# A change to a kernel

A Trainium2 kernel in Tile. Each change is traced through the code before it is run; then its result is given, and at the end why.

## The inputs

From the reference program:

~~~python
kernel_name = 'mk_xattn_seq_d1_seqx_r2_d3dc25'
_drawn_inputs = setup_inputs
def setup_inputs(seed: int=0):
    np.random.seed(seed)
    _w = jnp.asarray
    def _rec_inputs():
        import jax
        import jax.numpy as jnp
        _rk = jax.random.key(seed)
        x = -0.0003929 + 0.9999 * jax.random.normal(jax.random.fold_in(_rk, 1), (8, 512, 1024), jnp.float32)
        _lenS = 512 - jax.random.randint(jax.random.fold_in(_rk, 7), (8,), 0, max(1, 512 // 4) + 1, jnp.int32)
        _lenS2 = 512 - jax.random.randint(jax.random.fold_in(_rk, 8), (8,), 0, max(1, 512 // 4) + 1, jnp.int32)
        _ctx_2048P = jax.random.normal(jax.random.fold_in(_rk, 11), (8, 16, 1024), jnp.float32)
        _ctx_2048c = jax.random.dirichlet(jax.random.fold_in(_rk, 511), 0.3 * jnp.ones((16,), jnp.float32), (8, 512))
        _ctx_2048t = jnp.einsum('bsk,bkd->bsd', _ctx_2048c, _ctx_2048P)
        _ctx_2048t = _ctx_2048t * jax.lax.rsqrt(jnp.mean(jnp.square(_ctx_2048t)) + 1e-12) * 0.953939
        ctx_2048 = 2.81802e-05 + 1.00001 * (_ctx_2048t + 0.3 * jax.random.normal(jax.random.fold_in(_rk, 611), (8, 512, 1024), jnp.float32))
        return (x, ctx_2048)
    x, ctx_2048 = _rec_inputs()
    def _L0_xattn_setup():
        import jax, jax.numpy as jnp
        import numpy as np
        B, C1, C2, N = (8, 512, 512, 1024)
        D = C2 // 8
        key = jax.random.key(seed)
        ks = jax.random.split(key, 8)
        s1 = 1.0 / np.sqrt(C1)
        s2 = 1.0 / np.sqrt(C2)
        return {'x1': jax.random.normal(ks[0], (B, C1, N), jnp.float32), 'x2': jax.random.normal(ks[1], (B, C2, N), jnp.float32), 'Wq': jax.random.uniform(ks[2], (D, C1), jnp.float32, -s1, s1), 'bq': jax.random.uniform(ks[3], (D,), jnp.float32, -s1, s1), 'Wk': jax.random.uniform(ks[4], (D, C2), jnp.float32, -s2, s2), 'bk': jax.random.uniform(ks[5], (D,), jnp.float32, -s2, s2), 'Wv': jax.random.uniform(ks[6], (C1, C2), jnp.float32, -s2, s2), 'bv': jax.random.uniform(ks[7], (C1,), jnp.float32, -s2, s2)}
    _L0_xattn_all = _L0_xattn_setup()
    _L0_xattn_in = {k: v for k, v in _L0_xattn_all.items() if k in ('Wq', 'bq', 'Wk', 'bk', 'Wv', 'bv')}
    del _L0_xattn_all
    return {'x': x, 'ctx_2048': ctx_2048, 'L0_xattn_Wq': _L0_xattn_in['Wq'], 'L0_xattn_bq': _L0_xattn_in['bq'], 'L0_xattn_Wk': _L0_xattn_in['Wk'], 'L0_xattn_bk': _L0_xattn_in['bk'], 'L0_xattn_Wv': _L0_xattn_in['Wv'], 'L0_xattn_bv': _L0_xattn_in['bv']}
def setup_inputs(seed=0):
    import zlib
    import numpy as np
    out = dict(_drawn_inputs(seed))
    spreads = {}
    factors = {'L0_xattn_bq': 2.746, 'L0_xattn_bk': 8.0}
    for name, (base, spread) in spreads.items():
        noise = np.random.default_rng([zlib.crc32(name.encode()), seed]).standard_normal(out[name].shape)
        drawn = base * np.exp(spread * noise) if base else spread * noise
        out[name] = jnp.asarray(drawn.astype(out[name].dtype))
    for name, factor in factors.items():
        out[name] = (out[name] * factor).astype(out[name].dtype)
    return out
~~~

## The kernel

This version passes the check below. Parts that the changes do not touch are left out, as marked.

~~~python
from contextlib import ExitStack
import concourse.bass as bass
import concourse.tile as tile
from concourse import mybir
from concourse.bass import ts
from concourse.bass_isa import ReduceOp
from concourse._compat import with_exitstack
F32 = mybir.dt.float32
AF = mybir.ActivationFunctionType
ALU = mybir.AluOpType
@with_exitstack
def kernel_body(
    ctx: ExitStack,
    tc: tile.TileContext,
    x1: bass.AP,
    x2: bass.AP,
    x2T: bass.AP,
    x1h: bass.AP,
    x2h: bass.AP,
    wqk: bass.AP,
    wvT: bass.AP,
    out: bass.AP,
):
    nc = tc.nc
    P = 128
    B, C, N = x1.shape
    D = 64
    CT = C // P
    H = 512
    MH = N // P // 2
    WARM = 7
    lo, hi = slice(0, D), slice(D, 2 * D)
    const = ctx.enter_context(tc.tile_pool(name="const", bufs=1))
    sb = ctx.enter_context(tc.tile_pool(name="sb", bufs=1))
    dram = ctx.enter_context(
        tc.tile_pool(name="dram", bufs=2, space=bass.MemoryType.DRAM)
    )
    ps_s = ctx.enter_context(
        tc.tile_pool(name="ps_s", bufs=4, space=bass.MemoryType.PSUM)
    )
    ps_a = ctx.enter_context(
        tc.tile_pool(name="ps_a", bufs=1, space=bass.MemoryType.PSUM)
    )
    wqk_sb = const.tile([P, 2, wqk.shape[2]], F32, name="wqk_sb")
# ... lines 45 to 47 left out
    w = {
        k: const.tile([P, 2, C // 2], F32, name=f"w_{k}")
        for k in ("11", "12", "21", "22", "S1", "S2", "S4")
    }
    def load_values():
        for r in range(2):
            for k in range(2):
                nc.sync.dma_start(w[f"{r + 1}{k + 1}"], wvT[r, k])
    def left_sums(a, *ks):
        for k in ks:
            if k == "S3":
                nc.vector.tensor_tensor(a["21"], a["11"], a["21"], ALU.subtract)
                a["S3"] = a["21"]
            elif k == "S4":
                nc.vector.tensor_tensor(a[k], a["12"], a["S2"], ALU.subtract)
            else:
                x, y = {"S1": ("21", "22"), "S2": ("11", "S1")}[k]
                nc.vector.tensor_tensor(a[k], a[x], a[y], ALU.subtract)
    def value_sums(*ks):
        for k in ks:
            out, x, y, op = {
                "S1": ("S1", "21", "22", ALU.add),
                "S2": ("S2", "S1", "11", ALU.subtract),
                "S3": ("21", "11", "21", ALU.subtract),
                "S4": ("S4", "12", "S2", ALU.subtract),
            }[k]
            nc.vector.tensor_tensor(w[out], w[x], w[y], op)
        w["S3"] = w["21"]
    class Batch:
        def __init__(self, b):
            self.b = b
            self.a, self.e, self.t, self.y, self.o = {}, {}, {}, {}, {}
            self.mx, self.top, self.den, self.few, self.rden, self.row = {}, {}, {}, {}, {}, {}
            self.tmp, self.bank = {}, {}
            self.inner = {}
            self.six = 2 <= b < B - 2
            self.three = 2 <= b < B - 3
            self.one = b >= 1
    def load_x(s, x):
        s.x = sb.tile([P, CT, N], F32, tag="x", name=f"x_{s.b}_{x.tensor.name}")
        for c in range(CT):
            nc.sync.dma_start(s.x[:, c, :], x[s.b, ts(c, P), :])
    def load_a(s, *ks):
        for k in ks:
            s.a[k] = sb.tile(
                [P, MH, C // 2], F32, tag=f"a{k}", name=f"a{k}_{s.b}", bufs=1 + (k[0] == "2")
            )
            nc.sync.dma_start(s.a[k], x2T[s.b, int(k[0]) - 1, int(k[1]) - 1])
    def sum_a(s, *ks):
        for k in ks:
            if k != "S3":
                s.a[k] = sb.tile([P, MH, C // 2], F32, tag=f"a{k}", name=f"a{k}_{s.b}")
        left_sums(s.a, *ks)
    def copied_s4(s):
        s.a["S4"] = sb.tile([P, MH, C // 2], F32, tag="aS4", name=f"aS4_{s.b}")
        nc.scalar.mul(s.a["S4"], s.a["S2"], -1.0)
    def add_s4(s):
        nc.gpsimd.dma_start(s.a["S4"], x2T[s.b, 0, 1], accum_op=ALU.add)
    def begin_s1(s):
        s.a["S1"] = sb.tile([P, MH, C // 2], F32, tag="aS1", name=f"aS1_{s.b}")
        nc.scalar.mul(s.a["S1"], s.a["22"], -1.0)
    def end_s1(s):
        nc.gpsimd.dma_start(s.a["S1"], x2T[s.b, 1, 0], accum_op=ALU.add)
    def negate(s, k):
        if k == "S2":
            s.a[k] = sb.tile([P, MH, C // 2], F32, tag="aS2", name=f"aS2_{s.b}")
        else:
            s.a[k] = s.a["21"]
        nc.scalar.mul(s.a[k], s.a["S1" if k == "S2" else "21"], -1.0)
    def add_11(s, k):
        nc.gpsimd.dma_start(s.a[k], x2T[s.b, 0, 0], accum_op=ALU.add)
    def project(s, nm, w_sb, bank=None):
        if bank:
            ps = ps_a.tile([P, H], F32, tag=bank, name=f"ps_{nm}_{s.b}")
        else:
            ps = ps_s.tile([P, H], F32, tag="s", name=f"ps_{nm}_{s.b}")
# ... lines 124 to 133 left out
    def queries(s, bank=None):
        ps = project(s, "q", wq_sb, bank)
        s.q = sb.tile([P, N], F32, tag="q", name=f"q_{s.b}", bufs=2)
        def evict():
            halves = ((0, lo, hi), (1, hi, lo))
            for h, r, o in halves:
                nc.scalar.activation(
                    s.q[r, ts(h, H)], ps[r, :], AF.Identity, bias=bq_sb[r, :]
                )
            for h, r, o in halves:
                nc.sync.dma_start(s.q[o, ts(h, H)], s.q[r, ts(h, H)])
        return evict
    def keys(s, bank=None):
        ps = project(s, "k", wk_sb, bank)
        s.k = sb.tile([P, H], F32, tag="k", name=f"k_{s.b}")
        nc.scalar.activation(s.k, ps, AF.Identity, bias=bk_sb)
    def scores(s, h, i, bank=None, parts=(slice(0, 512),)):
        if i == 0:
            s.e[h] = sb.tile([P, 2, MH, H], F32, tag=f"e{h}", name=f"e_{s.b}_{h}")
        e = s.e[h]
        name = f"{s.b}_{h}_{i}"
        ps = [
            ps_a.tile([P, H], F32, tag=f"{bank}{g}", name=f"ps_s{bank}{g}_{name}")
            if bank else ps_s.tile([P, H], F32, tag="s", name=f"ps_s{g}_{name}")
            for g in range(2)
        ]
        def score(n):
            for g, r in ((0, lo), (1, hi)):
                nc.tensor.matmul(
                    ps[g][:, n], s.k[r, ts(i, P)], s.q[r, ts(h, H)][:, n], start=True, stop=True
                )
        for n in parts:
            score(n)
        def copy(*halves):
            for g in halves or range(2):
                nc.scalar.copy(e[:, g, i, :], ps[g])
        copy.ps, copy.score = ps, score
        return copy
    def fold(s, h, i, kind, op):
        e = s.e[h]
        if i == 1:
            tag = "r" if (kind, s.b, h) == ("sum", 0, 0) else "fold"
            s.mx[h] = sb.tile([P, 2, H], F32, tag=tag, name=f"{kind}_{s.b}_{h}")
        f = s.mx[h]
        nc.vector.tensor_tensor(f, e[:, :, 0, :] if i == 1 else f, e[:, :, i, :], op)
    def folds(s, h, kind, op, to=MH):
        for i in range(1, to):
            fold(s, h, i, kind, op)
            yield
    def fold_halves(s, h, op):
        f = s.mx[h]
        nc.vector.tensor_tensor(f[:, 0, :], f[:, 0, :], f[:, 1, :], op)
    def highest(s, h, halves=True):
        if halves:
            fold_halves(s, h, ALU.max)
        s.top[h] = sb.tile([P, H], F32, tag="top", name=f"top_{s.b}_{h}", bufs=2)
        nc.gpsimd.partition_all_reduce(s.top[h], s.mx[h][:, 0, :], P, ReduceOp.max)
    def total(s, h):
        fold_halves(s, h, ALU.add)
        reduce_total(s, h)
    def total_0(s):
        s.mx[0] = f = sb.tile([P, 2, H], F32, tag="fold", name=f"sum_{s.b}_0")
        x, y = (s.inner[i, "m"].rearrange("q z k (p f) -> q z k p f", p=D) for i in (1, 2))
        nc.vector.tensor_tensor(f.rearrange("q k (p z f) -> q z k p f", p=D, z=2), x, y, ALU.add)
        fold_halves(s, 0, ALU.add)
        s.den[0] = sb.tile([P, H], F32, tag="den", name=f"den_{s.b}_0", bufs=2)
        nc.gpsimd.partition_all_reduce(s.den[0], f[:, 0, :], P, ReduceOp.add)
        s.few[0] = sb.tile([D, 2, H // P], F32, tag="fews", name=f"fews_{s.b}", bufs=2)
        nc.gpsimd.dma_start(
            s.few[0].rearrange("p z f -> p (z f)"), s.den[0][0:1, :].rearrange("o (p f) -> o p f", p=D)
        )
    def sum_1(s):
        t = s.t["T3"]
        s.mx[1] = sb.tile([P, 2, H], F32, tag="fold", name=f"sum_{s.b}_1")
        nc.vector.tensor_tensor(s.mx[1], t[:, 0:2, :], t[:, 2:4, :], ALU.add)
        fold_halves(s, 1, ALU.add)
    def total_1(s):
        sum_1(s)
        reduce_total(s, 1)
    def reduce_total(s, h):
        s.den[h] = sb.tile([P, H], F32, tag="den", name=f"den_{s.b}_{h}", bufs=2)
        nc.gpsimd.partition_all_reduce(s.den[h], s.mx[h][:, 0, :], P, ReduceOp.add)
        s.few[h] = sb.tile([P, H // P], F32, tag="few", name=f"few_{s.b}_{h}", bufs=2)
        nc.gpsimd.dma_start(
            s.few[h], s.den[h][0:1, :].rearrange("o (p f) -> o p f", p=P)
        )
    def invert(s, h):
        few = s.few[h]
        s.row[h] = row = dram.tile([1, H], F32, tag="row", name=f"row_{s.b}_{h}")
        to = row.rearrange("o (p f) -> (o p) f", p=P)
        if h == 0 and s.b > 1:
            nc.vector.tensor_tensor(few[:, 0, :], few[:, 0, :], few[:, 1, :], ALU.add)
            to = row.rearrange("o (z p f) -> (o p) z f", z=2, p=D)
        nc.vector.reciprocal(few, few)
        nc.gpsimd.dma_start(to, few)
    def spread(s, h):
        s.rden[h] = s.den[h]
        queue = nc.sync if s.b >= B - 2 else nc.gpsimd
        queue.dma_start(s.rden[h], s.row[h].broadcast_to([P, H]))
    def shares(s, h):
        invert(s, h)
        spread(s, h)
    def first_exponentials(s, g, i):
        e = s.e[0][:, g, i, :]
        nc.vector.tensor_tensor(e, e, s.top[0], ALU.subtract)
        nc.scalar.activation(e, e, AF.Exp)
    def lower(s, h, i):
        e = s.e[h][:, :, i, :]
        top = s.top[h].unsqueeze(1).to_broadcast([P, 2, H])
        nc.vector.tensor_tensor(e, e, top, ALU.subtract)
    def lowers(s, h, of, to):
        for i in range(of, to):
            lower(s, h, i)
            yield
    def exponential(s, h, i):
        e = s.e[h][:, :, i, :]
        nc.scalar.activation(e, e, AF.Exp)
    def exponentials(s, h, i):
        lower(s, h, i)
        exponential(s, h, i)
    def right_sums(t, k):
        x, y, op = {
            "T1": ("12", "11", ALU.subtract),
            "T2": ("T1", "22", ALU.add),
            "T3": ("22", "12", ALU.add),
            "T2 of T3": ("T3", "11", ALU.subtract),
        }[k]
        nc.vector.tensor_tensor(t[k[:2]], t[x], t[y], op)
    def open_t(s):
        for n in ("T1", "T2"):
            s.t[n] = sb.tile([P, MH, H], F32, tag=f"e{n}", name=f"e{n}_{s.b}")
        e0, e1 = s.e[0], s.e[1]
        s.t |= {"11": e0[:, 0], "12": e1[:, 0], "21": e0[:, 1], "22": e1[:, 1]}
        s.t["T3"] = s.t["12"]
    def copy_t4(s, parts=(0, 2)):
        if parts[0] == 0:
            s.t["T4"] = sb.tile([P, MH, H], F32, tag="eT4", name=f"eT4_{s.b}")
        t4 = s.t["T4"]
        for i in parts:
            nc.scalar.mul(t4[:, i : i + 2, :], s.t["21"][:, i : i + 2, :], -1.0)
    def add_t4(s):
        t4 = s.t["T4"]
        for i in (0, 2):
            nc.gpsimd.dma_start(t4[:, i : i + 2, :], s.t["T2"][:, i : i + 2, :], accum_op=ALU.add)
    def begin_t1(s):
        for i in (0, 2):
            nc.scalar.mul(s.t["T1"][:, i : i + 2, :], s.t["22"][:, i : i + 2, :], -1.0)
    def end_t1(s):
        for i in (0, 2):
            nc.gpsimd.dma_start(
                s.t["T1"][:, i : i + 2, :], s.t["T2"][:, i : i + 2, :], accum_op=ALU.add
            )
    def sum_t3(s, i):
        t3 = s.t["T3"][:, i : i + 2, :]
        nc.gpsimd.dma_start(t3, s.t["22"][:, i : i + 2, :], accum_op=ALU.add)
    def copy_u6(s, j):
        if j == 0:
            s.tmp[6] = sb.tile([P, 2, H], F32, tag="u6", name=f"uy6_{s.b}")
        nc.scalar.copy(s.tmp[6][:, j, :], s.bank["a", j])
    def copy_u1(s, j):
        if j == 0:
            s.tmp[1] = sb.tile([P, 2, H], F32, tag="y22" if s.six else "yT1", name=f"uy1_{s.b}")
        nc.scalar.copy(s.tmp[1][:, j, :], s.bank["a", j])
    def sum_e(s, *ks):
        order = [(k, i) for i in (0, 2) for k in ks]
        for k, i in order if s.b == 0 else sorted(order):
            right_sums({n: v[:, i : i + 2, :] for n, v in s.t.items()}, k)
    def half_sums(s, part, *ks):
        for k in ks:
            right_sums({n: v[:, part, :] for n, v in s.t.items()}, k)
    def parts_6(s, k0):
        def part(j, k):
            nc.tensor.matmul(
                s.bank["a", j], s.a["S2"][:, k, ts(j, P)], s.t["T2"][:, k, :], start=False, stop=False, skip_group_check=True
            )
# ... lines 309 to 313 left out
        s.tmp[6] = sb.tile([P, 2, H], F32, tag="u6", name=f"uy6_{s.b}")
# ... lines 315 to 318 left out
    def keys_parts(s):
        ps = ps_s.tile([P, H], F32, tag="s", name=f"ps_k_{s.b}")
        s.k = sb.tile([P, H], F32, tag="k", name=f"k_{s.b}")
        def add(*tiles):
            for c in tiles:
                for h, r in ((0, lo), (1, hi)):
                    nc.tensor.matmul(
                        ps[r, :], wk_sb[:, c, :], s.x[:, c, ts(h, H)], start=(c == 0), stop=(c == CT - 1)
                    )
            if c == CT - 1:
                nc.scalar.activation(s.k, ps, AF.Identity, bias=bk_sb)
        return add
    def sum_y(s, k):
        y = s.y
        if k == "T2":
            for n in ("T1", "T2", "T4"):
                y[n] = sb.tile([P, 2, H], F32, tag=f"y{n}", name=f"y{n}_{s.b}")
            nc.vector.tensor_tensor(y["T2"], y["11"], y["T3"], ALU.add)
        else:
            nc.vector.tensor_tensor(y[k], y["22" if k == "T1" else "21"], y["T2"], ALU.subtract)
    def copy_yt4(s):
        nc.scalar.mul(s.y["T4"], s.y["T2"], -1.0)
    HALVES = left, right = slice(0, H // 2), slice(H // 2, H)
    MULT = {
# ... lines 343 to 350 left out
    def o_bank(s, bank):
        return {"a": "c", "c": "a"}[bank] if s.b == B - 1 else bank
    def multiply(s, stage, i, left, right, n_k, hook=None, rows=range(2)):
        ka, kb, bank, opens = MULT[i]
        if stage == "o":
            if i == 2:
                bank, opens = "c" if s.one else "p", False
            if bank != "p":
                bank = o_bank(s, bank)
        for j in rows:
            if opens:
                s.bank[bank, j] = ps_a.tile(
                    [P, H], F32, tag=f"{bank}{j}", name=f"ps_{stage}{bank}{j}_{s.b}_{i}"
                )
            ps = s.bank[bank, j]
            for k in range(n_k):
                nc.tensor.matmul(
                    ps,
                    left[ka][:, k, ts(j, P)],
                    right[kb][:, k, :],
                    start=opens and k == 0,
                    stop=i in (2, 3, 4) and k == n_k - 1,
                    skip_group_check=True,
                )
            if i in (1, 6, 5):
                if j == 0:
                    s.tmp[i] = sb.tile([P, 2, H], F32, tag=f"u{i}", name=f"u{stage}{i}_{s.b}")
                nc.scalar.copy(s.tmp[i][:, j, :], ps)
                if hook and j == 0:
                    hook()
    def multiply_o1(s):
        for j in range(2):
            s.bank["p", j] = ps = ps_s.tile([P, H], F32, tag="s", name=f"ps_o1{j}_{s.b}")
            for k in range(2):
                nc.tensor.matmul(
                    ps, w["11"][:, k, ts(j, P)], s.y["11"][:, k, :], start=k == 0, stop=False, skip_group_check=True
                )
            s.bank["a", j] = a = ps_a.tile([P, H], F32, tag=f"a{j}", name=f"ps_oa{j}_{s.b}_1")
            nc.scalar.copy(a, ps)
    LEFT = (
# ... lines 391 to 395 left out
    def weave(*streams):
        streams = list(streams)
        while streams:
            for stream in list(streams):
                if next(stream, "end") == "end":
                    streams.remove(stream)
    def singly(*operations):
        for operation in operations:
            operation()
            yield
    def in_turn(*streams):
        for stream in streams:
            yield from stream
    LEFT_SUM = (
# ... lines 410 to 414 left out
    def left_stream(s, i, x, tag):
        v = {f"{p + 1}{q + 1}": x[:, ts(q, MH // 2), ts(p, P)] for p in range(2) for q in range(2)}
        sums = sb.tile([P, 4, MH // 2, P], F32, tag=tag, name=f"aI{i}_{s.b}")
        s.inner[i] = v
        for z, (k, x, y, op) in enumerate(LEFT_SUM if i in (1, 2) else LEFT):
            v[k] = sums[:, z]
            nc.vector.tensor_tensor(v[k], v[x], v[y], op)
            yield
    def inner_left(s, i, x, tag):
        weave(left_stream(s, i, x, tag))
    def right_stream(s, i, x, *tags):
        half = x.shape[1] // 2
        v = {f"{q + 1}{r + 1}": x[:, ts(q, half), ts(r, H // 2)] for q in range(2) for r in range(2)}
        last = 4 // len(tags)
        shape = [P, last, half, H // 2]
        sums = [
            sb.tile(shape, F32, tag=t, name=f"eI{i}{t}_{s.b}") if isinstance(t, str) else t for t in tags
        ]
        if i in (1, 2):
            for z, k in enumerate(("T1", "T2", "T4", "T3")):
                v[k] = sums[z // last][:, z % last]
            s.inner[i, "t"], s.inner[i, "m"] = v, sums[-1][:, last - 2 : last]
            for k, x, y, op in (
                ("T3", "22", "12", ALU.add),
                ("T2", "T3", "11", ALU.subtract),
                ("T1", "12", "11", ALU.subtract),
                ("T4", "21", "T2", ALU.subtract),
            ):
                nc.vector.tensor_tensor(v[k], v[x], v[y], op)
                yield
            return
        both, t2, t4 = sums[0][:, 0:2], sums[-1][:, last - 2], sums[-1][:, last - 1]
        part = x.rearrange("p (q k) (r n) -> p q k r n", q=2, r=2)
        nc.vector.tensor_tensor(
            both, part[:, :, :, 1, :], part[:, 0].rearrange("p k r n -> p r k n"), ALU.subtract
        )
        s.inner[i, "t"] = v | {"T1": both[:, 0], "T3": both[:, 1], "T2": t2, "T4": t4}
        yield
        nc.vector.tensor_tensor(t2, both[:, 0], v["22"], ALU.subtract)
        yield
        nc.vector.tensor_tensor(t4, v["21"], t2, ALU.add)
        yield
    def inner_right(s, i, x, *tags):
        weave(right_stream(s, i, x, *tags))
    def inner_product(s, i, z, ps, opens, *copies):
# ... lines 460 to 470 left out
        for copy in copies:
            nc.scalar.copy(copy, ps)
    def inner_parts(s, i):
        ks = ("third", "chain") if i in ((1, 6, 7) if s.six else (2, 7)) else ("chain", "third")
        of = {k: ps_s.tile([P, H], F32, tag="s", name=f"ps_i{i}{k}_{s.b}")[:, left] for k in ks}
        return of["chain"], of["third"]
    def left_values(i, k):
        x = w[k]
        inner_w[i] = v = {f"{p + 1}{q + 1}": x[:, q : q + 1, ts(p, P)] for p in range(2) for q in range(2)}
        sums = const.tile([P, 4, 1, P], F32, name=f"w_I{k}")
        for z, (k, x, y, op) in enumerate(LEFT):
            v[k] = sums[:, z]
            nc.vector.tensor_tensor(v[k], v[x], v[y], op)
            yield
# ... lines 485 to 488 left out
    def multiply_573(s):
        s.inner["o7"], s.inner["o3"] = inner_w["o7"], inner_w["o3"]
        a = [ps_a.tile([P, H], F32, tag=f"a{j}", name=f"ps_oa{j}_{s.b}_7") for j in range(2)]
        chain, third = inner_parts(s, "o7")
        d = [ps_s.tile([P, H], F32, tag="s", name=f"ps_od{j}_{s.b}_3") for j in range(2)]
        for j in range(2):
            s.bank["a", j], s.bank["d", j] = a[j], d[j]
        v = sb.tile([P, H], F32, tag="top", name=f"vo73_{s.b}", bufs=2)
        v7, v3, copy = v[:, left], v[:, right], nc.scalar.copy
        u5 = s.tmp[5] = sb.tile([P, 2, H], F32, tag="u5", name=f"uo5_{s.b}")
        a0, a1, d0, d1 = ([x[:, left], x[:, right]] for x in (*a, *d))
# ... lines 500 to 515 left out
        def add_v(k, v):
            r, h = int(k[0]) - 1, int(k[1]) - 1
            x = s.x[:, 2 * r + 1, ts(h, H)].rearrange("p (a n) -> p a n", a=2)
            nc.vector.tensor_tensor(x, x, v.unsqueeze(1).to_broadcast([P, 2, H // 2]), ALU.add)
        for x in ORDER573:
# ... lines 521 to 535 left out
            elif x[0] == 4:
                part, k = divmod(x[1], 2)
                if x[1] == 2:
                    s.bank["last"] = last = ps_a.tile([P, H], F32, tag="c0", name="ps_last")
# ... lines 540 to 571 left out
    def multiply_all_573(s, hook):
        s.inner["o7"], s.inner["o3"] = inner_w["o7"], inner_w["o3"]
        (a0, a1), copy = (s.bank["a", 0], s.bank["a", 1]), nc.scalar.copy
        c0, c1 = (ps_a.tile([P, H], F32, tag=f"c{j}", name=f"ps_oc{j}_{s.b}_7") for j in range(2))
        s.bank["c", 0], s.bank["c", 1] = c0, c1
        (chain, third), (chain_3, third_3) = inner_parts(s, "o7"), inner_parts(s, "o3")
        v = sb.tile([P, H], F32, tag="top", name=f"vo73_{s.b}", bufs=2)
        v7, v3 = v[:, left], v[:, right]
        u5 = s.tmp[5] = sb.tile([P, 2, H], F32, tag="u5", name=f"uo5_{s.b}")
        u3 = s.tmp[3] = sb.tile([P, 2, H], F32, tag="r", name=f"uo3_{s.b}")
# ... lines 582 to 611 left out
        def complete(b1, v):
            b = b1.rearrange("p (a n) -> p a n", a=2)
            nc.vector.tensor_tensor(b, b, v.unsqueeze(1).to_broadcast([P, 2, H // 2]), ALU.add)
        return lambda: complete(c1, v7), lambda: complete(u3[:, 1, :], v3)
    def multiply_57(s, hook):
        s.inner["o7"] = inner_w["o7"]
        on, fresh = o_bank(s, "a"), o_bank(s, "c")
        bank = [ps_a.tile([P, H], F32, tag=f"{fresh}{j}", name=f"ps_o{fresh}{j}_{s.b}_7") for j in range(2)]
        s.bank[fresh, 0], s.bank[fresh, 1] = b0, b1 = bank
        chain, third = inner_parts(s, "o7")
        if s.one:
            v = sb.tile([P, H], F32, tag="top", name=f"vo7_{s.b}", bufs=2)[:, left]
        else:
            v = sb.tile([P, 2, H], F32, tag="aI3", name=f"vo7_{s.b}")[:, 0, left]
        s.tmp[5] = sb.tile([P, 2, H], F32, tag="u5", name=f"uo5_{s.b}")
# ... lines 627 to 655 left out
        def complete():
            b = b1.rearrange("p (a n) -> p a n", a=2)
            nc.vector.tensor_tensor(b, b, v.unsqueeze(1).to_broadcast([P, 2, H // 2]), ALU.add)
        return complete
    def multiply_seeded(s, i, v_tag, hooks={}, bank=None):
        bank = bank or MULT[i][2]
        def fresh(j):
            s.bank[bank, j] = ps = ps_a.tile(
                [P, H], F32, tag=f"{bank}{j}", name=f"ps_y{bank}{j}_{s.b}_{i}"
            )
            return ps
        b0 = fresh(0)
        chain, third = inner_parts(s, i)
        if v_tag == "top" or s.b == B - 1 and v_tag == "r":
            v = sb.tile([P, H], F32, tag="top", name=f"v{i}_{s.b}", bufs=2)[:, left]
        else:
            v = sb.tile([P, 2, H], F32, tag=v_tag, name=f"v{i}_{s.b}")[:, 0, left]
        seeded = s.six and i == 5
        if seeded:
            nc.scalar.copy(third, s.v6)
        def step(z, ps, opens, out=None, of=None):
            inner_product(s, i, z, ps, opens)
            if out is not None:
                nc.scalar.copy(out, of)
            if z in hooks:
                hooks[z]()
        step(1, chain, True, b0[:, left], chain)
        step(7, third, not seeded, v, third)
        if s.six and i == 6:
            s.v6 = v
        b1 = fresh(1)
        step(6, chain, False, b1[:, left], chain)
        step(2, b0[:, left], False)
        step(5, chain, False, b0[:, right], chain)
        step(4, b1[:, left], False, b1[:, right], chain)
        step(3, b0[:, right], False)
        def complete(b1=b1):
            b = b1.rearrange("p (a n) -> p a n", a=2)
            nc.vector.tensor_tensor(b, b, v.unsqueeze(1).to_broadcast([P, 2, H // 2]), ALU.add)
        return complete
# ... lines 696 to 707 left out
    def multiply_41(s):
        s.inner["o1"] = inner_w["o1"]
        last = s.b == B - 1
        *inner, four0, four1 = (
            ps_s.tile([P, H], F32, tag="s", name=f"ps_i4{k}_{s.b}")
# ... lines 713 to 715 left out
        c, a = (
            [ps_a.tile([P, H], F32, tag=f"{k}{j}", name=f"ps_o{k}{j}_{s.b}_1") for j in range(2)] for k in (to, grow)
# ... lines 718 to 720 left out
        if last:
            v = sb.tile([P, H], F32, tag="top", name=f"v41_{s.b}", bufs=2)
        else:
            v = sb.tile([P, 2, H], F32, tag="r", name=f"v41_{s.b}")[:, 0]
        v4, v1, copy = v[:, left], v[:, right], nc.scalar.copy
# ... lines 726 to 756 left out
        def complete(b1, v):
            b = b1.rearrange("p (a n) -> p a n", a=2)
            nc.vector.tensor_tensor(b, b, v.unsqueeze(1).to_broadcast([P, 2, H // 2]), ALU.add)
# ... lines 760 to 779 left out
        complete(four1, v4)
    def join_67(s):
        nc.vector.tensor_tensor(s.tmp[6], s.tmp[6], s.tmp[7], ALU.add)
    def copy_7(s, j):
        if j == 0:
            s.tmp[7] = sb.tile([P, 2, H], F32, tag="u1", name=f"uy7_{s.b}")
        nc.scalar.mul(s.tmp[7][:, j, :], s.bank["c", j], -1.0)
    def evict_t3(s):
        s.y["T3"] = y = sb.tile([P, 2, H], F32, tag="y12", name=f"yT3_{s.b}")
        for j in range(2):
            nc.vector.tensor_tensor(
                y[:, j, :], s.tmp[7][:, j, :], s.bank["c", j], ALU.subtract
            )
    def scale_y(s, *ks):
        for k in ks:
            rden = s.rden[k in ("T3", "22")].unsqueeze(1).to_broadcast([P, 2, H])
            nc.vector.tensor_tensor(s.y[k], s.y[k], rden, ALU.mult)
    RESULT = {"11": ("c", 1), "22": ("c", 5), "12": ("a", None), "21": ("c", 6)}
    def evict_y(s, k):
        bank, add = RESULT[k]
        if k == "21" and s.one:
            bank = "four"
        if k == "22":
            bank, add = "a", 6
        s.y[k] = y = sb.tile([P, 2, H], F32, tag=f"y{k}", name=f"y{k}_{s.b}")
        for j in (1, 0) if bank == "four" else range(2):
            if k == "21":
                nc.vector.tensor_tensor(y[:, j, :], s.tmp[add][:, j, :], s.bank[bank, j], ALU.subtract)
            else:
                nc.vector.tensor_tensor(y[:, j, :], s.bank[bank, j], s.tmp[add][:, j, :], ALU.add)
    def block(s, k, x):
        r, h = int(k[0]) - 1, int(k[1]) - 1
        return x[s.b, 2 * r * P : 2 * (r + 1) * P, ts(h, H)].rearrange("(t p) n -> p t n", p=P)
    def add_x1(s, k):
        nc.gpsimd.dma_start(s.tmp[RESULT[k][1]], block(s, k, x1), accum_op=ALU.add)
    def with_x1(s, k, j):
        r, h = int(k[0]) - 1, int(k[1]) - 1
        x = s.x[:, 2 * r + j, ts(h, H)]
        nc.vector.tensor_tensor(x, x, s.tmp[6 if k == "21" else 5][:, j, :], ALU.add)
    def evict_o(s, k, hook=None, rows=range(2), between=None):
        bank, add = RESULT[k] if k != "11" else ("c" if s.one else "p", None)
# ... lines 821 to 827 left out
        def bias(j):
            return bv_sb[2 * r + j]
# ... lines 830 to 835 left out
        if add is None:
            o = sb.tile([P, 2, H], F32, tag="u1" if k == "11" else "r", name=f"r{k}_{s.b}")
# ... lines 838 to 841 left out
        else:
            u = s.tmp[add]
            o = sb.tile([P, 2, H], F32, tag="y12", name=f"o{k}_{s.b}") if k == "21" else u
# ... lines 845 to 850 left out
        def leave():
            if k != "21":
                nc.gpsimd.dma_start(o, block(s, k, x1), accum_op=ALU.add)
            nc.sync.dma_start(block(s, k, out), o)
        if hook is None and k in ("12", "22"):
            return leave
        leave()
    def last_left(s, second=False):
        o = s.x[:, 3, left]
        if second:
            nc.vector.tensor_tensor(o, o, s.bank["last"][:, left], ALU.add)
            nc.sync.dma_start(out[s.b, ts(3, P), left], o)
        else:
            nc.vector.scalar_tensor_tensor(o, s.bank["a", 1][:, left], bv_sb[3], o, ALU.add, ALU.add)
    def finish(s):
        for j, n in ((0, slice(0, H)), (1, right)):
            o = s.x[:, 2 + j, n]
            nc.vector.scalar_tensor_tensor(o, s.bank["a", j][:, n], bv_sb[2 + j], o, ALU.add, ALU.add)
            nc.sync.dma_start(out[s.b, ts(2 + j, P), n], o)
    def add_tile(s, h, i):
        nc.gpsimd.dma_start(s.mx[h], s.e[h][:, :, i, :], accum_op=ALU.add)
    def copy_first(s, h):
        s.mx[h] = sb.tile([P, 2, H], F32, tag="eT2", name=f"sum_{s.b}_{h}")
        nc.scalar.copy(s.mx[h], s.e[h][:, :, 0, :])
    def sums(s, h):
        for i in range(1, MH):
            fold(s, h, i, "sum", ALU.add)
        total(s, h)
    def head_queries(s, x_sb, h, n, bank=None):
        if bank:
            ps = ps_a.tile([P, H], F32, tag=bank, name=f"ps_q_{s.b}_{h}")
        else:
            ps = ps_s.tile([P, H], F32, tag="s", name=f"ps_q_{s.b}_{h}")
        def add(*tiles):
            for c in tiles:
                for r in (lo, hi):
                    nc.tensor.matmul(
                        ps[r, n], wq_sb[:, c, :], x_sb[:, c, ts(h, H)][:, n], start=(c == 0), stop=(c == CT - 1)
                    )
            if c == CT - 1:
                nc.scalar.activation(s.q[:, ts(h, H)][:, n], ps[:, n], AF.Identity, bias=bq_sb)
        return add
    def head_keys(s, n, bank):
        ps = ps_a.tile([P, H], F32, tag=bank, name=f"ps_k{bank}_{s.b}")
        def add(*tiles):
            for c in tiles:
                for h, r in ((0, lo), (1, hi)):
                    nc.tensor.matmul(
                        ps[r, n], wk_sb[:, c, :], s.x[:, c, HALVES.index(n), h], start=(c == 0), stop=(c == CT - 1)
                    )
            if c == CT - 1:
                nc.scalar.activation(s.k[:, n], ps[:, n], AF.Identity, bias=bk_sb)
        return add
    def head(s):
        s.q = sb.tile([P, N], F32, tag="q", name=f"q_{s.b}", bufs=2)
        s.k = sb.tile([P, H], F32, tag="k", name=f"k_{s.b}")
        x1_sb = sb.tile([P, CT, N], F32, tag="x", name="x1_head")
        x2_sb = sb.tile([P, 2, MH, H], F32, tag="e1", name="x2_head")
        s.x = x2_sb.rearrange("p t c (h n) -> p c t h n", h=2)
        nc.scalar.dma_start(wqk_sb[:, 0], wqk[0])
        warm = const.tile([P, P], F32, name="warm")
        nc.vector.memset(warm, 0.0)
        ps = ps_a.tile([P, H], F32, tag="a0", name="ps_warm")
# ... lines 914 to 928 left out
        tiles = range(CT)
# ... lines 930 to 933 left out
        s.mx[0] = f = sb.tile([P, 2, H], F32, tag="fold", name=f"max_{s.b}_0")
        copies = [scores(s, 0, i) for i in range(2)]
        for g in range(2):
            nc.scalar.copy(s.e[0][:, g, 0, :], copies[0].ps[g])
            nc.vector.tensor_tensor(f[:, g, :], s.e[0][:, g, 0, :], copies[1].ps[g], ALU.max)
        fold_halves(s, 0, ALU.max)
        more_keys(2, 3)
        copies[1]()
        more_queries = [head_queries(s, x1_sb, 1, n) for n in HALVES]
        more_queries[0](0, 1)
        for i, bank in ((2, "a"), (3, "c")):
            copy = scores(s, 0, i, bank)
            for g in range(2):
                nc.vector.tensor_tensor(f[:, 0, :], f[:, 0, :], copy.ps[g], ALU.max)
            if i == 2:
                copy()
# ... lines 950 to 953 left out
        more_queries[0](2, 3)
        more_queries[1](*tiles)
        load_x(states[1], x1)
        copies = [scores(s, 1, 0, parts=(left,)), scores(s, 1, 1, "c", parts=(left,))]
        for copy in copies:
            copy.score(right)
        copies.append(scores(s, 1, 2))
        copies.pop(0)()
        copies.append(scores(s, 1, 3))
        for g in range(2):
            for i in range(MH):
                first_exponentials(s, g, i)
        for copy in copies:
            copy()
        fold(s, 0, 1, "sum", ALU.add)
        fold(s, 0, 2, "sum", ALU.add)
        fold(s, 1, 1, "max", ALU.max)
    def head_second(s, n):
        fold(s, 1, 2, "max", ALU.max)
        value_sums("S1", "S2")
        fold(s, 1, 3, "max", ALU.max)
        evict = queries(n)
        load_x(n, x2)
        evict()
        highest(s, 1)
        sum_a(s, "S2")
        value_sums("S3")
        for i in range(MH - 1):
            exponentials(s, 1, i)
    def scores_and(n, h, i_bank, bank, project):
        for i in range(MH):
            if n.b == B - 1 and h == 0 and i == 3:
                scores(n, h, i, "a")()
            else:
                scores(n, h, i, bank if i == i_bank else None)()
        return project()
    def nothing():
        pass
    def period(s, n, nn, nnn):
        late = s.b >= 1
        five = late and n is not None
        def first(i, rows=range(2)):
            multiply(s, "y", i, s.a, s.t, MH, rows=rows)
        def second(i):
            if i == 1:
                multiply_o1(s)
            else:
                multiply(s, "o", i, w, s.y, 2)
        def next_queries():
            evict = queries(nn, None if s.six else "c0")
            load_x(nn, x2)
            if late:
                return evict
            evict()
        def next_keys():
            keys(nn)
            if nnn:
                load_x(nnn, x1)
        def scores_0(*sums):
            then = scores_and(n, 0, 1, "c", next_queries if nn else nothing)
            if s.six:
                add_t4(s)
                copy_u6(s, 0)
                copy_u6(s, 1)
                nc.gpsimd.dma_start(s.tmp[6], s.tmp[1], accum_op=ALU.add)
                weave(folds(n, 0, "max", ALU.max), *sums)
                highest(n, 0)
            elif s.b:
                sums_7, = sums
                if nn is None:
                    next(sums_7)
                weave(sums_7, folds(n, 0, "max", ALU.max))
                highest(n, 0)
            return then
        def while_11(j):
            if five and j == 0 and nn:
                exponential(n, 0, 3)
        def while_57(j):
            if nn:
                exponential(n, 1, j)
            elif j == 0:
                exponential(n, 0, 3)
            else:
                exponential(n, 1, 0)
        def while_573(x):
            i = {None: 0, (3, 7): 1, (3, 5): 2}.get(x)
            if i is not None:
                exponential(n, 1, i)
                if i == 0:
                    open_t(n)
                elif i == 1:
                    sum_t3(n, 0)
                else:
                    exponential(n, 1, 3)
                    early_s2()
        def early_s2():
            negate(n, "S2")
            add_11(n, "S2")
        if not s.t:
            open_t(s)
        if s.b == 0:
            multiply(s, "y", 1, s.a, s.t, MH, hook=lambda: negate(s, "S3"))
            add_11(s, "S3")
            head_second(s, n)
            half_sums(s, slice(0, 1), "T1", "T2")
            half_sums(s, slice(1, 2), "T1", "T2")
            exponentials(s, 1, MH - 1)
            half_sums(s, slice(2, 3), "T1", "T2")
            copied_s4(s)
            add_s4(s)
            copy_t4(s)
            half_sums(s, slice(3, 4), "T1", "T2")
            fold(s, 0, 3, "sum", ALU.add)
            load_a(n, "11")
            weave(left_stream(s, 5, s.a["S1"], "i2"))
            first(2)
            total(s, 0)
            evict_y(s, "11")
            more_keys = keys_parts(n)
            more_keys(0, 1, 2, 3)
            load_x(nn, x1)
            parts_6(s, 0)
            parts_6(s, 2)
            sum_e(s, "T3")
            weave(right_stream(s, 5, s.t["T1"], "y21", "u5"))
            total_1(s)
            add_t4(s)
            load_a(n, "21", "22")
            scores_0()
            shares(s, 0)
            weave(left_stream(s, 7, s.a["S3"], "yT4"), right_stream(s, 7, s.t["T3"], "yT1", "yT2"))
            complete_5 = multiply_seeded(s, 5, "r")
            value_sums("S4")
            weave(left_stream(s, 3, s.a["S4"], "aI3"), right_stream(s, 3, s.t["22"], "eT1"))
            complete_5()
            complete_7 = multiply_seeded(s, 7, "y12")
            fold(n, 0, 1, "max", ALU.max)
            complete_7()
            copy_7(s, 0)
# ... lines 1093 to 1106 left out
        else:
# ... lines 1108 to 1168 left out
            if s.six:
                weave(left_stream(s, 7, s.a["S3"], "yT4"), sums_7)
            else:
                if n:
                    weave(left_stream(s, 7, s.a["S3"], "yT4"))
                if s.b == 1:
                    sum_a(s, "S4")
                    total_1(s)
            if n:
                if nn is None:
                    spread(s, 0)
                evict_q = scores_0(*(sums_5 if s.six else (sums_7,)))
                if nn:
                    spread(s, 0)
            if n is None:
                weave(sums_7, left_stream(s, 3, s.a["S4"], "aI3"))
            if s.six:
                complete_7 = multiply_seeded(s, 7, "y12", {6: evict_q})
            else:
                complete_5 = multiply_seeded(s, 5, "top", {6: evict_q} if five and nn else {}, "a")
            if n and nn is None:
                weave(left_stream(s, 3, s.a["S4"], "aI3"))
            if not s.six:
                complete_5()
            if s.b > 1 and not s.six:
                shares(s, 1)
            if n is None:
                for leave in s.leave:
                    leave()
            if n:
                sums_3 = right_stream(s, 3, s.t["22"], "eT2" if s.six else "eT1")
                if s.six:
                    weave(left_stream(s, 3, s.a["S4"], "a12"))
                    shares(s, 1)
                    complete_7()
                    weave(sums_3)
                else:
                    next(sums_3)
                    if s.b == 1:
                        shares(s, 1)
                    weave(*([left_stream(s, 3, s.a["S4"], "aI3")] if nn else []), sums_3)
                lower(n, 0, 0)
            else:
                inner_right(s, 3, s.t["22"], "eT1")
            hooks = {}
            if s.six:
                lower(n, 0, 1)
                complete_5 = multiply_seeded(s, 5, "yT4", {7: lambda: copy_7(s, 0), 6: lambda: copy_7(s, 1)}, "a")
                join_67(s)
                complete_5()
                evict_y(s, "22")
            else:
                complete_7 = multiply_seeded(s, 7, "y12")
                complete_7()
                hooks[7] = lambda: copy_7(s, 1)
                copy_7(s, 0)
            if n:
                hooks |= {6: lambda: exponential(n, 0, 0), 4: lambda: exponential(n, 0, 1)}
            if n and not s.six:
                lower(n, 0, 1)
            if n and nn is None:
                scale_y(s, "11")
                inner_right(s, "o1", s.y["11"], "i2")
            complete_3 = multiply_seeded(s, 3, "r", hooks, "c")
            if n is None:
                scale_y(s, "11")
                inner_right(s, "o1", s.y["11"], "i2")
            if n is None:
                right_4 = right_stream(s, 4, s.t["T4"], "eT2")
                next(right_4)
            if s.six:
                lower(n, 0, 2)
            else:
                join_67(s)
                evict_y(s, "22")
            if n is None:
                weave(right_4)
            if n:
                weave(left_stream(s, 4, s.a["22"], "aI3" if s.six else "a12"), right_stream(s, 4, s.t["T4"], "eT1" if s.six else "eT2"))
            complete_3()
            evict_t3(s)
        if n:
            if s.b:
                load_a(n, "11")
            if nn is None:
                load_x(n, x1)
            if nn:
                scores_and(n, 1, 2, "a", nothing)
            else:
                scores(n, 1, 0)()
# ... lines 1259 to 1263 left out
            if s.b == 0:
                exponential(n, 0, 0)
            if nn:
                if s.b:
                    begin_s1(n)
                    end_s1(n)
                next_keys()
        if five and nn is None:
            scale_y(s, "T3")
            fold(n, 1, 1, "max", ALU.max)
            sum_y(s, "T2")
            fold(n, 1, 2, "max", ALU.max)
        elif five:
            scale_y(s, "11")
            weave(
                right_stream(s, "o1", s.y["11"], "i2"),
                in_turn(singly(lambda: scale_y(s, "T3")), folds(n, 1, "max", ALU.max, 2)),
            )
            sum_y(s, "T2")
            fold(n, 1, 2, "max", ALU.max)
            scale_y(s, "22")
        else:
            if late:
                scale_y(s, "T3", "22")
            sum_y(s, "T2")
            if s.b == 0:
                sum_y(s, "T1")
        hooks = {}
        if s.b == 0:
            hooks = {6: lambda: exponential(n, 0, 1)}
        if five:
            fold(n, 1, 3, "max", ALU.max)
            if s.three:
                both = sb.tile([P, 2, 4, 1, H // 2], F32, tag="eT2", name=f"eIo37_{s.b}")
# ... lines 1298 to 1301 left out
            highest(n, 1)
            sums_o7 = right_stream(s, "o7", s.y["T3"], both[:, 1] if s.three else "eT2" if s.six else "eT1")
            next(sums_o7)
            next(products, None)
            if nn:
                copy_yt4(s)
            if s.six:
                exponential(n, 0, 2)
            if nn is None:
                begin_s1(n)
                end_s1(n)
        elif late:
            weave(multiply_41(s))
        else:
            complete_4 = multiply_seeded(s, 4, "r", hooks)
            copy_first(n, 0)
            complete_4()
            begin_s1(n)
            end_s1(n)
        if n:
            load_a(n, "12")
        if nn:
            load_a(nn, "21", "22")
        evict_y(s, "21")
        scale_y(s, "21")
        if five and nn:
            nc.gpsimd.dma_start(s.y["T4"], s.y["21"], accum_op=ALU.add)
        if n is None:
            sum_y(s, "T1")
        if five:
            if nn is None:
                scale_y(s, "22")
            sum_y(s, "T1")
            weave(
                in_turn(
                    lowers(n, 0, 2 + s.six, MH),
                    left_values("o3", "S4") if s.b == 1 else (),
                    lowers(n, 1, 0, 2),
                ),
                in_turn(sums_o7, sums_o3 if s.three else ()),
            )
        if s.b == 0:
            add_tile(n, 0, 1)
            sum_y(s, "T4")
        if n is None:
            sum_y(s, "T4")
            inner_right(s, "o7", s.y["T3"], "eT1")
        if s.b == 0:
            second(1)
        if s.b == 0:
            exponentials(n, 0, 2)
            lower(n, 0, 3)
            add_tile(n, 0, 2)
            inner_right(s, "o7", s.y["T3"], "eT1")
            weave(folds(n, 1, "max", ALU.max))
            highest(n, 1)
            inner_left(n, 1, n.a["11"], "i2")
        second(6)
        if s.b == 0:
            exponential(n, 0, 3)
        if five and not s.six:
            exponential(n, 0, 2)
        if s.b == 0:
            negate(n, "S3")
        elif n:
            add_x1(s, "21")
        else:
            nc.gpsimd.dma_start(s.x[:, 2:4, 0:H], s.tmp[6], accum_op=ALU.add)
        second(2)
        evict_o(s, "11", while_11 if n else None)
# ... lines 1372 to 1464 left out
_OUT = (8, 512, 1024)
def kernel(x, ctx_2048, L0_xattn_Wq, L0_xattn_bq, L0_xattn_Wk, L0_xattn_bk, L0_xattn_Wv, L0_xattn_bv):
# ... lines 1467 to 1486 left out
    for name, a in laid.items():
        a = _np.ascontiguousarray(a)
        arrays[f"in_{name}_dram"] = a
        args.append(nc.dram_tensor(f"in_{name}_dram", a.shape, mybir.dt.from_np(a.dtype), kind="ExternalInput").ap())
    args.append(nc.dram_tensor("out_0_dram", _OUT, F32, kind="ExternalOutput").ap())
# ... lines 1492 to 1496 left out
~~~

## The check

Each version is built for the chip and then run in the instruction-level simulator with its race detector on. The run must end, and the outputs must be finite and agree with the reference within bounds. A version can fail by a data race, a semaphore race, a deadlock, NaN or inf, wrong values, a read of memory that it has not written, or a refusal by the build. The simulator fills memory that was never written with NaN and refuses most reads of bytes that still belong to an earlier tile. Tile gives a tile its slot at its first write; tiles of one tag take their slots in the order in which the code first writes them, while other ready work may be reordered; a deadlock over slots is found when the kernel is built.

## Change 1, to the kernel above

~~~diff
--- before.py
+++ after.py
@@ -241,6 +241,15 @@
         e = s.e[h][:, :, i, :]
         top = s.top[h].unsqueeze(1).to_broadcast([P, 2, H])
         nc.vector.tensor_tensor(e, e, top, ALU.subtract)
+    def turn_top(s):
+        nc.scalar.mul(s.top[0], s.top[0], -1.0)
+    def lower_late(s):
+        top = s.top[0].unsqueeze(1).to_broadcast([P, 2, H])
+        nc.gpsimd.dma_start(s.e[0][:, :, 3, :], top, accum_op=ALU.add)
+    def copy_22(s):
+        s.y["22"] = sb.tile([P, 2, H], F32, tag="y22", name=f"y22_{s.b}")
+        for j in range(2):
+            nc.scalar.copy(s.y["22"][:, j, :], s.bank["a", j])
     def lowers(s, h, of, to):
         for i in range(of, to):
             lower(s, h, i)
@@ -954,6 +963,9 @@
         more_queries[0](2, 3)
         more_queries[1](*tiles)
         load_x(states[1], x1)
+        s.a["S3"] = sb.tile([P, MH, C // 2], F32, tag="a21", name=f"aS3_{s.b}", bufs=2)
+        nc.scalar.mul(s.a["S3"], s.a["21"], -1.0)
+        add_11(s, "S3")
         copies = [scores(s, 1, 0, parts=(left,)), scores(s, 1, 1, "c", parts=(left,))]
         for copy in copies:
             copy.score(right)
@@ -1010,13 +1022,14 @@
             if nnn:
                 load_x(nnn, x1)
         def scores_0(*sums):
-            then = scores_and(n, 0, 1, "c", next_queries if nn else nothing)
+            then = scores_and(n, 0, 1 + s.six, "c", next_queries if nn else nothing)
             if s.six:
                 add_t4(s)
                 copy_u6(s, 0)
                 copy_u6(s, 1)
                 nc.gpsimd.dma_start(s.tmp[6], s.tmp[1], accum_op=ALU.add)
-                weave(folds(n, 0, "max", ALU.max), *sums)
+                early = [lambda: None] * 3 + [lambda: invert(s, 1)] if s.three else []
+                weave(folds(n, 0, "max", ALU.max), *sums, singly(*early))
                 highest(n, 0)
             elif s.b:
                 sums_7, = sums
@@ -1052,8 +1065,7 @@
         if not s.t:
             open_t(s)
         if s.b == 0:
-            multiply(s, "y", 1, s.a, s.t, MH, hook=lambda: negate(s, "S3"))
-            add_11(s, "S3")
+            multiply(s, "y", 1, s.a, s.t, MH)
             head_second(s, n)
             half_sums(s, slice(0, 1), "T1", "T2")
             half_sums(s, slice(1, 2), "T1", "T2")
@@ -1199,7 +1211,10 @@
                 sums_3 = right_stream(s, 3, s.t["22"], "eT2" if s.six else "eT1")
                 if s.six:
                     weave(left_stream(s, 3, s.a["S4"], "a12"))
-                    shares(s, 1)
+                    if s.three:
+                        spread(s, 1)
+                    else:
+                        shares(s, 1)
                     complete_7()
                     weave(sums_3)
                 else:
@@ -1214,9 +1229,15 @@
             if s.six:
                 lower(n, 0, 1)
                 complete_5 = multiply_seeded(s, 5, "yT4", {7: lambda: copy_7(s, 0), 6: lambda: copy_7(s, 1)}, "a")
-                join_67(s)
+                if s.three:
+                    nc.gpsimd.dma_start(s.tmp[6], s.tmp[7], accum_op=ALU.add)
+                else:
+                    join_67(s)
                 complete_5()
-                evict_y(s, "22")
+                if s.three:
+                    hooks[7] = lambda: copy_22(s)
+                else:
+                    evict_y(s, "22")
             else:
                 complete_7 = multiply_seeded(s, 7, "y12")
                 complete_7()
@@ -1230,13 +1251,20 @@
                 scale_y(s, "11")
                 inner_right(s, "o1", s.y["11"], "i2")
             complete_3 = multiply_seeded(s, 3, "r", hooks, "c")
+            if s.three:
+                lower(n, 0, 2)
+                turn_top(n)
+                lower_late(n)
+                nc.gpsimd.dma_start(s.y["22"], s.tmp[6], accum_op=ALU.add)
             if n is None:
                 scale_y(s, "11")
                 inner_right(s, "o1", s.y["11"], "i2")
             if n is None:
                 right_4 = right_stream(s, 4, s.t["T4"], "eT2")
                 next(right_4)
-            if s.six:
+            if s.three:
+                pass
+            elif s.six:
                 lower(n, 0, 2)
             else:
                 join_67(s)
@@ -1245,6 +1273,9 @@
                 weave(right_4)
             if n:
                 weave(left_stream(s, 4, s.a["22"], "aI3" if s.six else "a12"), right_stream(s, 4, s.t["T4"], "eT1" if s.six else "eT2"))
+            if s.three:
+                scale_y(s, "11")
+                inner_right(s, "o1", s.y["11"], "i2")
             complete_3()
             evict_t3(s)
         if n:
@@ -1273,6 +1304,12 @@
             fold(n, 1, 1, "max", ALU.max)
             sum_y(s, "T2")
             fold(n, 1, 2, "max", ALU.max)
+        elif s.three:
+            scale_y(s, "T3")
+            fold(n, 1, 1, "max", ALU.max)
+            sum_y(s, "T2")
+            fold(n, 1, 2, "max", ALU.max)
+            scale_y(s, "22")
         elif five:
             scale_y(s, "11")
             weave(
@@ -1334,7 +1371,7 @@
             sum_y(s, "T1")
             weave(
                 in_turn(
-                    lowers(n, 0, 2 + s.six, MH),
+                    lowers(n, 0, MH if s.three else 2 + s.six, MH),
                     left_values("o3", "S4") if s.b == 1 else (),
                     lowers(n, 1, 0, 2),
                 ),
~~~

### Trace

1. The diff in order.
 - New helpers: `turn_top` negates `top[0]` in place on ScalarE. `lower_late` adds a broadcast of it into tile 3 of `e[0]` by an accumulating DMA. `copy_22` copies banks a0 and a1 into a tile of tag `y22`.
 - `head`: `S3` of batch 0 becomes a second tile of tag `a21`. The hook and `add_11` in `period` go.
 - `scores_0`: for `six`, the pair on banks c0/c1 is i=2 instead of i=1. For `three`, `invert(s, 1)` joins the weave, and later only `spread(s, 1)` runs.
 - `three`: `join_67` becomes a DMA add, and `evict_y(s, "22")` becomes hook 7 plus a DMA add. The lowering of tiles 2 and 3 is rearranged.
 - `three`: `scale_y(s, "11")` and `inner_right(s, "o1", ...)` move ahead of `complete_3`, with a matching `elif`. The late `lowers` starts at MH.

2. Ranges: B=8, so `six` is b=2..5 and `three` is b=2..4. Every `three` batch has n, nn and nnn (b=4 gives 5, 6, 7), so `five and nn` holds. MH=4. Batch 5 stays on `join_67`, `evict_y` and `shares`.

3. Who wrote `s.a["21"]` before the head reads it? The load of batch 0 is among left-out lines. The printed passing code needs it later, in the hook, so its exact place is not visible. `add_11` takes its source from DRAM `x2T`, so it needs no loaded `a["11"]`. The formula stays 11 − 21.

4. Can the second `a21` tile starve the tag? `load_a` gives `a21` `1 + (k[0] == "2")` = 2 buffers, and the new tile passes `bufs=2`. Slots in write order: a21_0 takes slot 0, aS3_0 slot 1, and a21_1 slot 0 after the readers of a21_0. a21_2, loaded at the end of period 0, takes slot 1 after `left_stream(s, 7, ...)` and `multiply_seeded(s, 7, ...)` have read S3. Both are earlier in the code. The shape is unchanged and the buffer count does not grow.

5. Does anything still expect `a["21"]` to be S3 for batch 0? The printed product reads `s.a["S3"]`, which the head sets. `sum_a(s, "S2")` uses 11 and S1. Batch 1 still calls `negate(n, "S3")` in place. Nothing printed reads the old alias.

6. Score banks for `six`: i=0 and i=1 take four `ps_s` buffers, i=2 takes c0/c1, and i=3 takes two `ps_s` again. Each pair is evicted at once by the returned `copy`, so i=3 waits only for the copies of i=0. n.b is 3..6, so the special case `n.b == B - 1` does not mix in. The queries projection then takes another `ps_s` buffer, freed by copies already coded. No cycle forms.

7. Is `few[1]` written before `invert(s, 1)`? `singly` runs one lambda per round, so the three empty ones fill rounds 1–3 and `invert` runs in round 4, after the three folds. `total_1` for `six` is not printed between `scores_0` and the old `shares(s, 1)`. It lies in left-out lines, before the weave or in a woven stream. In the first place the order closes; the second cannot be seen, and no printed line points to it.

8. DRAM tag `row` is in a pool with `bufs=2`. `row[0]` is read by `spread(s, 0)`, which follows `scores_0`, and `row[1]` is a tile of its own. The earlier batch's rows were read by its own spreads. `spread(s, 1)` reads the row later, and Tile orders that DMA on the write's completion.

9. Hook order for 22. The hooks of `multiply_seeded(s, 5, ...)` run `copy_7(s, 0)` at z=7 and `copy_7(s, 1)` at z=6; the steps go 1, 7, 6, so the tile exists for j=1. The DMA then gives tmp6 += tmp7, as `join_67` did. `hooks[7]` is set before `hooks |= {6: ..., 4: ...}`, so it survives.

10. Does `copy_22` read finished banks? `complete_5()` adds v into a1 before `multiply_seeded(s, 3, ..., "c")` starts, and that call allocates only c banks and `ps_s`. `s.bank["a", j]` still names the product of 5. ScalarE may read PSUM and writes SBUF here. The DMA then adds tmp6, SBUF to SBUF, so y22 = a + tmp6 + tmp7, the old sum. Tile orders the copies, the two accumulates and the later `scale_y(s, "22")` by data.

11. Is tag `y22` free? For `six` it holds `tmp[1]`, whose last printed read is the accumulate into `tmp[6]` inside `scores_0`. That precedes the hook, so the slot releases without depending on anything later.

12. Lowering. `lower(n, 0, 0)`, `(n, 0, 1)` and `(n, 0, 2)` read the positive top, all coded before `turn_top(n)`. After it, `lower_late` adds −top to tile 3 only. The late stream is `lowers(n, 0, 4, 4)`, empty, where it used to run i=3. So each tile is lowered once: 0 and 1 before product 3, 2 after it, 3 by DMA. `exponential(n, 0, 3)` comes from `while_11`, later. No printed read of `top[0]` remains.

13. Is that DMA legal? It is issued from GpSimd, which the Trainium skill requires for accumulation. The source repeats [P, 2, H] with step 0, and the DMA page says a source may repeat. The destination `e[0][:, :, 3, :]` names each element once, partitions come from dim 0, and both sides are fp32. The same page warns that another write between an accumulate's read and write is lost. The folds and the later exponential touch these bytes, and Tile holds each on the semaphore of its predecessor.

14. Earlier `scale_y(s, "11")`: `spread(s, 0)` precedes it, and y11 is evicted in left-out lines, since no printed call for these batches lies between. The `elif s.three` branch omits the second scaling, so y11 is scaled once; T3 is scaled before `sum_y(s, "T2")`, and 22 once. The `nn is None` branch cannot catch a `three` batch.

15. Tag `i2`: the o1 sums are [P,4,1,256], 4 KiB, equal to a left stream's [P,4,2,128]. No printed user of `i2` lies between the new and old places for these batches, so first-write order is unchanged. Earlier holders, if any, lie in left-out lines and would have been read by products already coded.

16. Weighing: no certain fault emerges. The riskiest new access is the accumulate of the negated top into tile 3; it closes because all three positive reads precede `turn_top(n)` and the late range is empty. Residual doubt sits with the left-out place of `total_1` and the head's load. The forecast is a pass.

Verdict before the run: it passes the check (chance of passing: 80 in 100).

### Result

The version passed the check.

## Why change 1 passed

A near version deadlocked:

~~~text
DeadlockException: Deadlock detected!
Tile x_5_in_x1_dram_1678 (needed by I-1679, InstDMACopy from kernel.py::89) is waiting for a slot of tag 'x' of pool 'sb' (bufs=1); all of that tag's slots are held by x_4_in_x2_dram_1487.
Tile ps_sa0_3_1_2_1652 (needed by I-1654, InstMatmult from kernel.py::162) is waiting for a slot of tag 'a0' of pool 'ps_a' (bufs=1); all of that tag's slots are held by ps_ya0_2_5_1560.
If the tiles on a line above must be live at the same time, raise bufs= for their tag or give some of them another tag.
  line 1523, in kernel: with _tile.TileContext(nc) as tc:
~~~

From that version to this one:

~~~diff
--- before.py
+++ after.py
@@ -246,6 +246,9 @@
     def lower_late(s):
         top = s.top[0].unsqueeze(1).to_broadcast([P, 2, H])
-        for i in (2, 3):
-            nc.gpsimd.dma_start(s.e[0][:, :, i, :], top, accum_op=ALU.add)
+        nc.gpsimd.dma_start(s.e[0][:, :, 3, :], top, accum_op=ALU.add)
+    def copy_22(s):
+        s.y["22"] = sb.tile([P, 2, H], F32, tag="y22", name=f"y22_{s.b}")
+        for j in range(2):
+            nc.scalar.copy(s.y["22"][:, j, :], s.bank["a", j])
     def lowers(s, h, of, to):
         for i in range(of, to):
@@ -1232,5 +1235,7 @@
                     join_67(s)
                 complete_5()
-                if not s.three:
+                if s.three:
+                    hooks[7] = lambda: copy_22(s)
+                else:
                     evict_y(s, "22")
             else:
@@ -1248,6 +1253,8 @@
             complete_3 = multiply_seeded(s, 3, "r", hooks, "c")
             if s.three:
+                lower(n, 0, 2)
                 turn_top(n)
                 lower_late(n)
+                nc.gpsimd.dma_start(s.y["22"], s.tmp[6], accum_op=ALU.add)
             if n is None:
                 scale_y(s, "11")
@@ -1303,5 +1310,4 @@
             sum_y(s, "T2")
             fold(n, 1, 2, "max", ALU.max)
-            evict_y(s, "22")
             scale_y(s, "22")
         elif five:
~~~

The easiest place to break is the life of the `a0`/`a1` tiles of product 5. The rule, from the message: tag `a0` has `bufs=1`, so the next tile of that tag waits until the old one is released.

In the near version `evict_y(s, "22")` stood after `fold(n, 1, 2, "max", ALU.max)` in the `three` branch. It reads `s.bank["a", j]`, so it held `ps_ya0_2_5_1560`. But `scores_and(n, 1, 2, "a", nothing)` is coded before it and needs a new `a0` tile, the `ps_sa0_3_1_2_1652` of the message. The fold coded before the eviction needs those scores. Why the scheduler did not bring the eviction forward, the message does not say. The `x` line is likely a consequence: `keys(nn)`, after those scores, still has to read `x_4_in_x2`, and `x_5_in_x1` waits for that slot.

Here `hooks[7] = lambda: copy_22(s)` copies both banks to SBUF during product 3, which opens only `c` banks and `ps_s` tiles. All printed readers of the `a` tiles are thus coded before the scores ask for them. The sum is completed by `nc.gpsimd.dma_start(s.y["22"], s.tmp[6], accum_op=ALU.add)`, which needs no PSUM.

The same hunks also move tile 2 from the DMA to `lower(n, 0, 2)`; no run isolates that.

The trace in hindsight. The forecast was right. Steps 9 and 10 decide it: the hook survives `hooks |=`, runs at z=7 after `complete_5()`, and reads the product 5 banks while product 3 opens only `c` banks and `ps_s` in PSUM. They prove correct contents, but do not go on to the later `scores_and(n, 1, 2, "a", nothing)`, whose `a0` request is what an eviction left late blocks. Step 16 ranks the negated top as the riskiest access instead. Steps 3, 7, 14 and 15 rested partly on left-out lines; the pass settles those doubts for the build and simulator. A chip run is not run.

To carry over. When the eviction of a single-buffered PSUM tile is moved or replaced, find the next tile of the same tag in code order and check that the last reader of the old tile is coded before its first write.
